# Expert phase: fixed PSUM banks used in rotation, and matmul widths chosen at run time from each expert's token count

A Trainium2 kernel in Tile, reviewed for correctness before it was run.

## The reference

~~~python
import numpy as np
import jax
import jax.numpy as jnp
def _softmax(x, axis=-1):
    return jax.nn.softmax(x, axis=axis)
def _gelu(x):
    return jax.nn.gelu(x, approximate=True)
def _silu(x):
    return jax.nn.silu(x)
def _sigmoid(x):
    return jax.nn.sigmoid(x)
def _layernorm(x, axis=-1, eps=1e-05):
    m = jnp.mean(x, axis=axis, keepdims=True)
    v = jnp.var(x, axis=axis, keepdims=True)
    return (x - m) / jnp.sqrt(v + eps)
def _scatter_add(tgt, idx, src, axis=0):
    return tgt.at[idx].add(src)
def _segment_sum(src, seg, n):
    return jax.ops.segment_sum(src, seg, n)
kernel_name = 'mk_xattn_ffn_d1_seqx_r4_a1f975'
def setup_inputs(seed: int=0):
    np.random.seed(seed)
    _w = jnp.asarray
    def _rec_inputs():
        import jax
        import jax.numpy as jnp
        _rk = jax.random.key(seed)
        x = 7.22e-05 + 1 * jax.random.normal(jax.random.fold_in(_rk, 1), (4, 512, 512), jnp.float32)
        _lenS = 512 - jax.random.randint(jax.random.fold_in(_rk, 7), (4,), 0, max(1, 512 // 4) + 1, jnp.int32)
        _lenS2 = 512 - jax.random.randint(jax.random.fold_in(_rk, 8), (4,), 0, max(1, 512 // 4) + 1, jnp.int32)
        _ctx_1024P = jax.random.normal(jax.random.fold_in(_rk, 11), (4, 16, 256), jnp.float32)
        _ctx_1024c = jax.random.dirichlet(jax.random.fold_in(_rk, 511), 0.3 * jnp.ones((16,), jnp.float32), (4, 512))
        _ctx_1024t = jnp.einsum('bsk,bkd->bsd', _ctx_1024c, _ctx_1024P)
        _ctx_1024t = _ctx_1024t * jax.lax.rsqrt(jnp.mean(jnp.square(_ctx_1024t)) + 1e-12) * 0.953939
        ctx_1024 = -0.000673644 + 1.00013 * (_ctx_1024t + 0.3 * jax.random.normal(jax.random.fold_in(_rk, 611), (4, 512, 256), jnp.float32))
        return (x, ctx_1024)
    x, ctx_1024 = _rec_inputs()
    def _L0_xattn_setup():
        import jax, jax.numpy as jnp
        import numpy as np
        B, S1, S2, DCA = (2, 512, 256, 16)
        QDIM, KDIM, H = (512, 256, 16)
        HD = QDIM // H
        SCALE = HD ** (-0.5)
        EPS = 1e-06
        DCA_WEIGHT = 1.0
        def _ln(t, w, b):
            m = jnp.mean(t, axis=-1, keepdims=True)
            v = jnp.var(t, axis=-1, keepdims=True)
            return (t - m) * jax.lax.rsqrt(v + EPS) * w + b
        def _attn(q, k, v):
            s = jnp.einsum('bhqd,bhkd->bhqk', q, k) * SCALE
            p = jax.nn.softmax(s, axis=-1)
            return jnp.einsum('bhqk,bhkd->bhqd', p, v)
        key = jax.random.key(seed)
        ks = jax.random.split(key, 8)
        w = lambda k, shape: jax.random.normal(k, shape, jnp.float32) * 0.02
        return {'x': jax.random.normal(ks[0], (B, S1, QDIM), jnp.float32), 'y': jax.random.normal(ks[1], (B, S2 + DCA, KDIM), jnp.float32), 'Wq': w(ks[2], (QDIM, QDIM)), 'bq': jnp.zeros((QDIM,), jnp.float32), 'Wk': w(ks[3], (KDIM, QDIM)), 'bk': jnp.zeros((QDIM,), jnp.float32), 'Wv': w(ks[4], (KDIM, QDIM)), 'bv': jnp.zeros((QDIM,), jnp.float32), 'Wkv_dca': w(ks[5], (KDIM, 2 * QDIM)), 'bkv_dca': jnp.zeros((2 * QDIM,), jnp.float32), 'qn_w': jnp.ones((HD,), jnp.float32), 'qn_b': jnp.zeros((HD,), jnp.float32), 'kn_w': jnp.ones((HD,), jnp.float32), 'kn_b': jnp.zeros((HD,), jnp.float32), 'kn_dca_w': jnp.ones((HD,), jnp.float32), 'kn_dca_b': jnp.zeros((HD,), jnp.float32), 'Wo': w(ks[6], (QDIM, QDIM)), 'bo': jnp.zeros((QDIM,), jnp.float32)}
    _L0_xattn_all = _L0_xattn_setup()
    _L0_xattn_in = {k: v for k, v in _L0_xattn_all.items() if k in ('Wq', 'bq', 'Wk', 'bk', 'Wv', 'bv', 'Wkv_dca', 'bkv_dca', 'qn_w', 'qn_b', 'kn_w', 'kn_b', 'kn_dca_w', 'kn_dca_b', 'Wo', 'bo')}
    del _L0_xattn_all
    def _L0_ffn_setup():
        import jax, jax.numpy as jnp
        import numpy as np
        TOP_K = 6
        CAP_FACTOR = 2
        def _shared_swiglu(x, wg, wu, wd):
            return jax.nn.silu(x @ wg.T) * (x @ wu.T) @ wd.T
        key = jax.random.key(seed)
        ks = jax.random.split(key, 8)
        B, S, D, E, F, FS = (4, 512, 512, 64, 352, 704)
        scale = jnp.float32(0.02)
        return {'hidden_states': jax.random.normal(ks[0], (B, S, D), jnp.float32), 'gate_w': jax.random.normal(ks[1], (E, D), jnp.float32) * scale, 'w_gate': jax.random.normal(ks[2], (E, F, D), jnp.float32) * scale, 'w_up': jax.random.normal(ks[3], (E, F, D), jnp.float32) * scale, 'w_down': jax.random.normal(ks[4], (E, D, F), jnp.float32) * scale, 'sh_gate': jax.random.normal(ks[5], (FS, D), jnp.float32) * scale, 'sh_up': jax.random.normal(ks[6], (FS, D), jnp.float32) * scale, 'sh_down': jax.random.normal(ks[7], (D, FS), jnp.float32) * scale}
    _L0_ffn_all = _L0_ffn_setup()
    _L0_ffn_in = {k: v for k, v in _L0_ffn_all.items() if k in ('gate_w', 'w_gate', 'w_up', 'w_down', 'sh_gate', 'sh_up', 'sh_down')}
    del _L0_ffn_all
    return {'x': x, 'ctx_1024': ctx_1024, 'L0_xattn_Wq': _L0_xattn_in['Wq'], 'L0_xattn_bq': _L0_xattn_in['bq'], 'L0_xattn_Wk': _L0_xattn_in['Wk'], 'L0_xattn_bk': _L0_xattn_in['bk'], 'L0_xattn_Wv': _L0_xattn_in['Wv'], 'L0_xattn_bv': _L0_xattn_in['bv'], 'L0_xattn_Wkv_dca': _L0_xattn_in['Wkv_dca'], 'L0_xattn_bkv_dca': _L0_xattn_in['bkv_dca'], 'L0_xattn_qn_w': _L0_xattn_in['qn_w'], 'L0_xattn_qn_b': _L0_xattn_in['qn_b'], 'L0_xattn_kn_w': _L0_xattn_in['kn_w'], 'L0_xattn_kn_b': _L0_xattn_in['kn_b'], 'L0_xattn_kn_dca_w': _L0_xattn_in['kn_dca_w'], 'L0_xattn_kn_dca_b': _L0_xattn_in['kn_dca_b'], 'L0_xattn_Wo': _L0_xattn_in['Wo'], 'L0_xattn_bo': _L0_xattn_in['bo'], 'L0_ffn_gate_w': _L0_ffn_in['gate_w'], 'L0_ffn_w_gate': _L0_ffn_in['w_gate'], 'L0_ffn_w_up': _L0_ffn_in['w_up'], 'L0_ffn_w_down': _L0_ffn_in['w_down'], 'L0_ffn_sh_gate': _L0_ffn_in['sh_gate'], 'L0_ffn_sh_up': _L0_ffn_in['sh_up'], 'L0_ffn_sh_down': _L0_ffn_in['sh_down']}
def reference(x, ctx_1024, L0_xattn_Wq, L0_xattn_bq, L0_xattn_Wk, L0_xattn_bk, L0_xattn_Wv, L0_xattn_bv, L0_xattn_Wkv_dca, L0_xattn_bkv_dca, L0_xattn_qn_w, L0_xattn_qn_b, L0_xattn_kn_w, L0_xattn_kn_b, L0_xattn_kn_dca_w, L0_xattn_kn_dca_b, L0_xattn_Wo, L0_xattn_bo, L0_ffn_gate_w, L0_ffn_w_gate, L0_ffn_w_up, L0_ffn_w_down, L0_ffn_sh_gate, L0_ffn_sh_up, L0_ffn_sh_down):
    import jax
    import jax.numpy as jnp
    def _L0_xattn_ref(x, y, Wq, bq, Wk, bk, Wv, bv, Wkv_dca, bkv_dca, qn_w, qn_b, kn_w, kn_b, kn_dca_w, kn_dca_b, Wo, bo):
        import jax, jax.numpy as jnp
        import numpy as np
        B, S1, S2, DCA = (2, 512, 256, 16)
        QDIM, KDIM, H = (512, 256, 16)
        HD = QDIM // H
        SCALE = HD ** (-0.5)
        EPS = 1e-06
        DCA_WEIGHT = 1.0
        def _ln(t, w, b):
            m = jnp.mean(t, axis=-1, keepdims=True)
            v = jnp.var(t, axis=-1, keepdims=True)
            return (t - m) * jax.lax.rsqrt(v + EPS) * w + b
        def _attn(q, k, v):
            s = jnp.einsum('bhqd,bhkd->bhqk', q, k) * SCALE
            p = jax.nn.softmax(s, axis=-1)
            return jnp.einsum('bhqk,bhkd->bhqd', p, v)
        b, s1, _ = x.shape
        y_dca = y[:, -DCA:, :]
        y_main = y[:, :-DCA, :]
        kv_dca = (y_dca @ Wkv_dca + bkv_dca).reshape(b, DCA, 2, H, HD)
        k_dca = _ln(kv_dca[:, :, 0], kn_dca_w, kn_dca_b)
        v_dca = kv_dca[:, :, 1]
        s2 = y_main.shape[1]
        q = _ln((x @ Wq + bq).reshape(b, s1, H, HD), qn_w, qn_b)
        kv = jnp.concatenate([y_main @ Wk + bk, y_main @ Wv + bv], axis=-1)
        kv = kv.reshape(b, s2, H, 2 * HD)
        k = _ln(kv[..., :HD], kn_w, kn_b)
        v = kv[..., HD:]
        qT = q.transpose(0, 2, 1, 3)
        ctx = _attn(qT, k.transpose(0, 2, 1, 3), v.transpose(0, 2, 1, 3))
        ctx = ctx.transpose(0, 2, 1, 3).reshape(b, s1, QDIM)
        ctx_dca = _attn(qT, k_dca.transpose(0, 2, 1, 3), v_dca.transpose(0, 2, 1, 3))
        ctx_dca = ctx_dca.transpose(0, 2, 1, 3).reshape(b, s1, QDIM)
        ctx = ctx + DCA_WEIGHT * ctx_dca
        return ctx @ Wo + bo
    def _L0_ffn_ref(hidden_states, gate_w, w_gate, w_up, w_down, sh_gate, sh_up, sh_down):
        import jax, jax.numpy as jnp
        import numpy as np
        TOP_K = 6
        CAP_FACTOR = 2
        def _shared_swiglu(x, wg, wu, wd):
            return jax.nn.silu(x @ wg.T) * (x @ wu.T) @ wd.T
        B, S, D = hidden_states.shape
        E = gate_w.shape[0]
        x = hidden_states.reshape(-1, D)
        N = x.shape[0]
        A = N * TOP_K
        C = CAP_FACTOR * ((A + E - 1) // E)
        scores = jax.nn.softmax(x @ gate_w.T, axis=-1)
        topk_w, topk_idx = jax.lax.top_k(scores, TOP_K)
        topk_w = topk_w / (topk_w.sum(-1, keepdims=True) + 1e-20)
        flat_e = topk_idx.reshape(-1)
        flat_w = topk_w.reshape(-1)
        order = jnp.argsort(flat_e)
        se = flat_e[order]
        st = order // TOP_K
        sw = flat_w[order]
        counts = jnp.bincount(flat_e, length=E)
        offsets = jnp.cumsum(counts) - counts
        pos = jnp.arange(A) - offsets[se]
        valid = pos < C
        pos_c = jnp.minimum(pos, C - 1)
        buf = jnp.zeros((E, C, D), x.dtype).at[se, pos_c].add(jnp.where(valid[:, None], x[st], jnp.zeros((), x.dtype)))
        g = jnp.einsum('ecd,efd->ecf', buf, w_gate)
        u = jnp.einsum('ecd,efd->ecf', buf, w_up)
        eo = jnp.einsum('ecf,edf->ecd', jax.nn.silu(g) * u, w_down)
        gathered = eo[se, pos_c] * (sw * valid.astype(sw.dtype))[:, None]
        y = jnp.zeros_like(x).at[st].add(gathered).reshape(B, S, D)
        return y + _shared_swiglu(hidden_states, sh_gate, sh_up, sh_down)
    x = x + _L0_xattn_ref(_layernorm(x, axis=-1), ctx_1024, L0_xattn_Wq, L0_xattn_bq, L0_xattn_Wk, L0_xattn_bk, L0_xattn_Wv, L0_xattn_bv, L0_xattn_Wkv_dca, L0_xattn_bkv_dca, L0_xattn_qn_w, L0_xattn_qn_b, L0_xattn_kn_w, L0_xattn_kn_b, L0_xattn_kn_dca_w, L0_xattn_kn_dca_b, L0_xattn_Wo, L0_xattn_bo)
    x = x + _L0_ffn_ref(_layernorm(x, axis=-1), L0_ffn_gate_w, L0_ffn_w_gate, L0_ffn_w_up, L0_ffn_w_down, L0_ffn_sh_gate, L0_ffn_sh_up, L0_ffn_sh_down)
    return x
_drawn_inputs = setup_inputs
def setup_inputs(seed=0):
    import zlib
    import numpy as np
    out = dict(_drawn_inputs(seed))
    spreads = {'L0_xattn_bq': (0.0, 0.691),
     'L0_xattn_bk': (0.0, 0.1),
     'L0_xattn_bv': (0.0, 0.1),
     'L0_xattn_bkv_dca': (0.0, 0.1),
     'L0_xattn_qn_w': (1.0, 0.6),
     'L0_xattn_qn_b': (0.0, 0.8),
     'L0_xattn_kn_w': (1.0, 0.6),
     'L0_xattn_kn_b': (0.0, 0.8),
     'L0_xattn_kn_dca_w': (1.0, 0.6),
     'L0_xattn_kn_dca_b': (0.0, 0.8),
     'L0_xattn_bo': (0.0, 0.1)}
    factors = {'L0_ffn_gate_w': 3.404,
     'L0_ffn_w_gate': 3.22,
     'L0_ffn_w_up': 3.164,
     'L0_ffn_w_down': 3.147}
    for name, (base, spread) in spreads.items():
        noise = np.random.default_rng([zlib.crc32(name.encode()), seed]).standard_normal(out[name].shape)
        drawn = base * np.exp(spread * noise) if base else spread * noise
        out[name] = jnp.asarray(drawn.astype(out[name].dtype))
    for name, factor in factors.items():
        out[name] = (out[name] * factor).astype(out[name].dtype)
    return out
~~~

## The kernel before

This version passed the check below.

~~~python
from contextlib import ExitStack
import concourse.bass as bass
import concourse.tile as tile
from concourse import mybir
from concourse.masks import make_identity, make_upper_triangular
from concourse._compat import with_exitstack
F32 = mybir.dt.float32
I32 = mybir.dt.int32
U32 = mybir.dt.uint32
AF = mybir.ActivationFunctionType
ALU = mybir.AluOpType
AX = mybir.AxisListType
P = 128
B, S, D = 4, 512, 512
SC, KD = 512, 256
DCA = 16
SM = SC - DCA
H, HD = 16, 32
NT = B * S // P
TB = S // P
NC = D // P
E, F, TOPK = 64, 352, 6
CAP = 2 * ((B * S * TOPK + E - 1) // E)
CT = CAP // P
NCOL = E * CT
NSLOT = P * NCOL
FS = 704
FC = [(0, 128), (128, 128), (256, 96)]
FSC = [(i * P, min(P, FS - i * P)) for i in range((FS + P - 1) // P)]
SCALE = HD ** -0.5
LN_EPS, QK_EPS = 1e-5, 1e-6
BEFORE = 2
FAR = float(1 << 20)
@with_exitstack
def xattn_moe_kernel(ctx, tc, a, out):
    nc = tc.nc
    const = ctx.enter_context(tc.tile_pool(name="const", bufs=1))
    keep = ctx.enter_context(tc.tile_pool(name="keep", bufs=1))
    dram = ctx.enter_context(tc.tile_pool(name="dram", bufs=1, space=bass.MemoryType.DRAM))
    h2_d = dram.tile([B * S, D], F32, name="h2_d")
    list_d = dram.tile([NSLOT, 1], I32, name="list_d")
    eo_d = dram.tile([NSLOT, D], F32, name="eo_d")
    acc = keep.tile([P, NT, D], F32, name="acc")
    for t in range(TB):
        nc.sync.dma_start(acc[:, t, :], a["x"][t * P:(t + 1) * P, :])
    ident = const.tile([P, P], F32, name="ident")
    make_identity(nc, ident)
    before = const.tile([P, P], F32, name="before")
    make_upper_triangular(nc, before, val=1.0, diag=False)
    ones = const.tile([P, P], F32, name="ones")
    nc.gpsimd.memset(ones, 1.0)
    mhalf = const.tile([P, H], F32, name="mhalf")
    nc.gpsimd.memset(mhalf, -0.5)
    expert_id = const.tile([P, E], F32, name="expert_id")
    nc.gpsimd.iota(expert_id, pattern=[[1, E]], base=0, channel_multiplier=0,
                   allow_small_or_imprecise_dtypes=True)
    slot0 = const.tile([P, E], F32, name="slot0")
    nc.gpsimd.iota(slot0, pattern=[[CT, E]], base=0, channel_multiplier=0,
                   allow_small_or_imprecise_dtypes=True)
    token_id = const.tile([P, NT], I32, name="token_id")
    nc.gpsimd.iota(token_id, pattern=[[P, NT]], base=0, channel_multiplier=1)
    zero_i = const.tile([P, NCOL], I32, name="zero_i")
    nc.gpsimd.memset(zero_i, 0)
    nc.gpsimd.dma_start(list_d.rearrange("(p c) o -> p (c o)", p=P), zero_i)
    slot_get = keep.tile([P, NT, TOPK], I32, name="slot_get")
    top_w = keep.tile([P, NT, TOPK], F32, name="top_w")
    taken = keep.tile([P, E], F32, name="taken")
    nc.gpsimd.memset(taken, 0.0)
    def rstd_of(pool, var, n, eps, tag):
        ve = pool.tile([P, n], F32, tag=tag + "_ve", name=tag + "_ve")
        nc.vector.tensor_scalar(ve, var, eps, None, ALU.add)
        r = pool.tile([P, n], F32, tag=tag + "_r", name=tag + "_r")
        nc.gpsimd.tensor_tensor(r, ve, mhalf[:, :n], ALU.pow)
        return r
    def layernorm(pool, dst, src, tag):
        st = pool.tile([P, 6], F32, tag=tag + "_st", name=tag + "_st")
        nc.vector.bn_stats(st, src)
        mv = pool.tile([P, 2], F32, tag=tag + "_mv", name=tag + "_mv")
        nc.vector.bn_aggr(mv, st)
        r = rstd_of(pool, mv[:, 1:2], 1, LN_EPS, tag)
        nc.vector.tensor_scalar(dst, src, mv[:, 0:1], r, ALU.subtract, ALU.mult)
    with ExitStack() as att:
        wts = att.enter_context(tc.tile_pool(name="wts", bufs=1))
        kvp = att.enter_context(tc.tile_pool(name="kvp", bufs=2))
        w2 = att.enter_context(tc.tile_pool(name="w2", bufs=2))
        small = att.enter_context(tc.tile_pool(name="small", bufs=4))
        ps_s = att.enter_context(tc.tile_pool(name="ps_s", bufs=2, space=bass.MemoryType.PSUM))
        ps_t = att.enter_context(tc.tile_pool(name="ps_t", bufs=2, space=bass.MemoryType.PSUM))
        ps_c = att.enter_context(tc.tile_pool(name="ps_c", bufs=1, space=bass.MemoryType.PSUM))
        ps_m = att.enter_context(tc.tile_pool(name="ps_m", bufs=1, space=bass.MemoryType.PSUM))
        wq = wts.tile([P, NC, D], F32, name="wq")
        wkv = wts.tile([P, KD // P, 2 * D], F32, name="wkv")
        wdca = wts.tile([P, KD // P, 2 * D], F32, name="wdca")
        wo = wts.tile([P, NC, D], F32, name="wo")
        gate = wts.tile([P, NC, E], F32, name="gate")
        bq = wts.tile([P, D], F32, name="bq")
        bo = wts.tile([P, D], F32, name="bo")
        bkv = wts.tile([P, 2 * D], F32, name="bkv")
        btail = wts.tile([P, 2 * D], F32, name="btail")
        lnp = wts.tile([P, 6, HD], F32, name="lnp")
        nc.sync.dma_start(wkv, a["wkv"].rearrange("(c p) n -> p c n", p=P))
        nc.sync.dma_start(bkv, a["bkv"].partition_broadcast(P))
        nc.scalar.dma_start(wdca, a["wdca"].rearrange("(c p) n -> p c n", p=P))
        tail = SM % P
        nc.scalar.dma_start(btail[:tail, :], a["bkv"].partition_broadcast(tail))
        nc.scalar.dma_start(btail[tail:, :], a["bdca"].partition_broadcast(P - tail))
        for i, n in enumerate(("qn_w", "qn_b", "kn_w", "kn_b")):
            nc.scalar.dma_start(lnp[:, i, :], a[n].partition_broadcast(P))
        for i, (n, m) in enumerate((("kn_w", "kn_dca_w"), ("kn_b", "kn_dca_b"))):
            nc.scalar.dma_start(lnp[:tail, 4 + i, :], a[n].partition_broadcast(tail))
            nc.scalar.dma_start(lnp[tail:, 4 + i, :], a[m].partition_broadcast(P - tail))
        nc.sync.dma_start(wq, a["wq"].rearrange("(c p) n -> p c n", p=P))
        nc.sync.dma_start(bq, a["bq"].partition_broadcast(P))
        nc.sync.dma_start(wo, a["wo"].rearrange("(c p) n -> p c n", p=P))
        nc.sync.dma_start(bo, a["bo"].partition_broadcast(P))
        nc.sync.dma_start(gate, a["gate_wT"].rearrange("(c p) n -> p c n", p=P))
        lnq = wts.tile([P, 2, HD], F32, name="lnq")
        nc.vector.tensor_scalar(lnq, lnp[:, 0:2, :], SCALE, None, ALU.mult)
        def transposed(dst, src, n):
            tp = ps_t.tile([P, n, P], F32, tag="tp", name="tp")
            for c in range(n):
                nc.tensor.transpose(tp[:, c, :], src[:, c * P:(c + 1) * P], ident)
            nc.scalar.copy(dst, tp)
        def head_norm(dst, src, w, b):
            def heads(v):
                return v.unsqueeze(2).to_broadcast([P, H, HD])
            def lanes(v):
                return v.unsqueeze(1).to_broadcast([P, H, HD])
            mean = small.tile([P, H], F32, tag="hn_mean", name="hn_mean")
            nc.vector.tensor_reduce(mean, src, AX.X, ALU.add)
            nc.vector.tensor_scalar(mean, mean, 1.0 / HD, None, ALU.mult)
            cen = w2.tile([P, H, HD], F32, tag="hn_cen", name="hn_cen")
            nc.vector.tensor_tensor(cen, src, heads(mean), ALU.subtract)
            sq = w2.tile([P, H, HD], F32, tag="hn_sq", name="hn_sq")
            nc.gpsimd.tensor_tensor(sq, cen, cen, ALU.mult)
            yield
            var = small.tile([P, H], F32, tag="hn_var", name="hn_var")
            nc.vector.tensor_reduce(var, sq, AX.X, ALU.add)
            nc.vector.tensor_scalar(var, var, 1.0 / HD, None, ALU.mult)
            r = rstd_of(small, var, H, QK_EPS, "hn")
            yield
            nc.vector.tensor_tensor(sq, cen, heads(r), ALU.mult)
            nc.gpsimd.tensor_tensor(cen, sq, lanes(w), ALU.mult)
            nc.gpsimd.tensor_tensor(dst, cen, lanes(b), ALU.add)
            yield
        def context_tile(b, i, kT, kv):
            y = w2.tile([P, KD], F32, tag="y", name="y")
            nc.sync.dma_start(y, a["ctx"][b * SC + i * P:b * SC + (i + 1) * P, :])
            yield
            last = i == SC // P - 1
            yT = w2.tile([P, KD // P, P], F32, tag="yT", name="yT")
            transposed(yT, y, KD // P)
            parts = [(yT, wkv)]
            if last:
                yD = w2.tile([P, KD // P, P], F32, tag="yD", name="yD", bufs=1)
                nc.gpsimd.memset(yD, 0.0)
                nc.gpsimd.tensor_copy(yD[:, :, tail:], yT[:, :, tail:])
                yM = w2.tile([P, KD // P, P], F32, tag="yM", name="yM", bufs=1)
                nc.gpsimd.memset(yM, 0.0)
                nc.gpsimd.tensor_copy(yM[:, :, :tail], yT[:, :, :tail])
                parts = [(yM, wkv), (yD, wdca)]
            yield
            for n in range(2):
                pk = ps_m.tile([P, D], F32, tag="mm", name="pk")
                steps = [(l[:, c, :], r[:, c, n * D:(n + 1) * D]) for l, r in parts for c in range(KD // P)]
                for s, (l, r) in enumerate(steps):
                    nc.tensor.matmul(pk, l, r, start=s == 0, stop=s == len(steps) - 1)
                nc.vector.tensor_tensor(kv[:, i, n * D:(n + 1) * D], pk,
                                        (btail if last else bkv)[:, n * D:(n + 1) * D], ALU.add)
                yield
            kn = w2.tile([P, D], F32, tag="kn", name="kn")
            k = kv[:, i, :].rearrange("p (h t d) -> p h t d", h=H, t=2)[:, :, 0, :]
            j = 4 if last else 2
            yield from head_norm(kn.rearrange("p (h d) -> p h d", h=H), k, lnp[:, j, :], lnp[:, j + 1, :])
            transposed(kT[:, :, i * P:(i + 1) * P], kn, NC)
        def query_tile(t, qT):
            xn = w2.tile([P, D], F32, tag="xn", name="xn")
            layernorm(small, xn, acc[:, t, :], "ln1")
            nc.gpsimd.tensor_tensor(acc[:, t, :], acc[:, t, :], bo, ALU.add)
            yield
            xnT = w2.tile([P, NC, P], F32, tag="T", name="xnT", bufs=3)
            transposed(xnT, xn, NC)
            yield
            pq = ps_m.tile([P, D], F32, tag="mm", name="pq")
            for c in range(NC):
                nc.tensor.matmul(pq, xnT[:, c, :], wq[:, c, :], start=c == 0, stop=c == NC - 1)
            q = w2.tile([P, D], F32, tag="q", name="q")
            nc.vector.tensor_tensor(q, pq, bq, ALU.add)
            qn = w2.tile([P, D], F32, tag="qn", name="qn")
            yield from head_norm(qn.rearrange("p (h d) -> p h d", h=H), q.rearrange("p (h d) -> p h d", h=H),
                                 lnq[:, 0, :], lnq[:, 1, :])
            transposed(qT, qn, NC)
        def scores(qT, kT, j):
            ps = ps_s.tile([P, 2, SC], F32, tag="ps", name="ps")
            for i in range(2):
                c, r = divmod(2 * j + i, H // NC)
                r0 = r * HD
                nc.tensor.matmul(ps[:, i, :], qT[r0:r0 + HD, c, :], kT[r0:r0 + HD, c, :],
                                 start=True, stop=True)
            nm = small.tile([P, 2], F32, tag="nm", name="nm")
            nc.vector.tensor_reduce(nm, ps[:, :, :SM], AX.X, ALU.max, negate=True)
            nd = small.tile([P, 2], F32, tag="nd", name="nd")
            nc.vector.tensor_reduce(nd, ps[:, :, SM:], AX.X, ALU.max, negate=True)
            pr = w2.tile([P, 2, SC], F32, tag="pr", name="pr", bufs=3)
            sums = small.tile([P, 2, 2], F32, tag="sums", name="sums")
            for i in range(2):
                nc.scalar.activation(pr[:, i, :SM], ps[:, i, :SM], AF.Exp, bias=nm[:, i:i + 1],
                                     accum_out=sums[:, 0, i:i + 1])
            sh = small.tile([P, 2, DCA], F32, tag="sh", name="sh")
            nc.vector.tensor_tensor(sh, ps[:, :, SM:], nd.unsqueeze(2).to_broadcast([P, 2, DCA]), ALU.add)
            nc.scalar.activation(pr[:, :, SM:], sh, AF.Exp)
            return pr, sums
        def normalize(pr, sums):
            nc.vector.tensor_reduce(sums[:, 1, :], pr[:, :, SM:], AX.X, ALU.add)
            rs = small.tile([P, 2, 2], F32, tag="rs", name="rs")
            nc.vector.reciprocal(rs, sums)
            for i in range(2):
                nc.vector.tensor_scalar(pr[:, i, :SM], pr[:, i, :SM], rs[:, 0, i:i + 1], None, ALU.mult)
            nc.vector.tensor_tensor(pr[:, :, SM:], pr[:, :, SM:],
                                    rs[:, 1, :].unsqueeze(2).to_broadcast([P, 2, DCA]), ALU.mult)
        def turned(pr):
            pT = []
            for i in range(2):
                tp = ps_t.tile([P, SC // P, P], F32, tag="tp", name="tp")
                for c in range(SC // P):
                    nc.tensor.transpose(tp[:, c, :], pr[:, i, c * P:(c + 1) * P], ident)
                pT.append(w2.tile([P, SC // P, P], F32, tag="pT", name="pT", bufs=3))
                if i:
                    nc.scalar.copy(pT[i], tp)
                else:
                    nc.vector.tensor_copy(pT[i], tp)
            return pT
        def values(pc, pT, kv, j):
            for i in range(2):
                h = 2 * j + i
                c0, r = divmod(h, H // NC)
                v0 = h * 2 * HD + HD
                for c in range(SC // P):
                    nc.tensor.matmul(pc[r * HD:(r + 1) * HD, c0, :], kv[:, c, v0:v0 + HD], pT[i][:, c, :],
                                     start=c == 0, stop=c == SC // P - 1)
        def finish(t, cT):
            po = ps_m.tile([P, D], F32, tag="mm", name="po")
            for c in range(NC):
                nc.tensor.matmul(po, cT[:, c, :], wo[:, c, :], start=c == 0, stop=c == NC - 1)
            nc.vector.tensor_tensor(acc[:, t, :], po, acc[:, t, :], ALU.add)
            h2 = w2.tile([P, D], F32, tag="h2", name="h2")
            layernorm(small, h2, acc[:, t, :], "ln2")
            nc.sync.dma_start(h2_d[t * P:(t + 1) * P, :], h2)
            yield
            hT = w2.tile([P, NC, P], F32, tag="T", name="hT", bufs=3)
            transposed(hT, h2, NC)
            yield
            pl = ps_m.tile([P, D], F32, tag="mm", name="pl")
            for c in range(NC):
                nc.tensor.matmul(pl[:, :E], hT[:, c, :], gate[:, c, :], start=c == 0, stop=c == NC - 1)
            nm = small.tile([P, 1], F32, tag="r_nm", name="r_nm")
            nc.vector.tensor_reduce(nm, pl[:, :E], AX.X, ALU.max, negate=True)
            ex = small.tile([P, E], F32, tag="r_ex", name="r_ex")
            se = small.tile([P, 1], F32, tag="r_se", name="r_se")
            nc.scalar.activation(ex, pl[:, :E], AF.Exp, bias=nm, accum_out=se)
            yield
            re = small.tile([P, 1], F32, tag="r_re", name="r_re")
            nc.vector.reciprocal(re, se)
            nc.vector.tensor_scalar(ex, ex, re, None, ALU.mult)
            top = small.tile([P, 8], F32, tag="r_top", name="r_top")
            nc.vector.max(top, ex)
            ti = small.tile([P, 8], U32, tag="r_ti", name="r_ti")
            nc.vector.max_index(ti, top, ex)
            tf = small.tile([P, 8], F32, tag="r_tf", name="r_tf")
            nc.vector.tensor_copy(tf, ti)
            hot = w2.tile([P, TOPK, E], F32, tag="r_hot", name="r_hot")
            nc.vector.tensor_tensor(hot, expert_id.unsqueeze(1).to_broadcast([P, TOPK, E]),
                                    tf[:, :TOPK].unsqueeze(2).to_broadcast([P, TOPK, E]), ALU.is_equal)
            goes = small.tile([P, E], F32, tag="r_goes", name="r_goes")
            nc.vector.tensor_reduce(goes, hot.rearrange("p k e -> p e k"), AX.X, ALU.add)
            pp = ps_m.tile([P, D], F32, tag="mm", name="pp")
            nc.tensor.matmul(pp[:, :E], before, goes, start=True, stop=False)
            nc.tensor.matmul(pp[:, :E], ones, taken, start=False, stop=True)
            place = small.tile([P, E], F32, tag="r_place", name="r_place")
            nc.scalar.copy(place, pp[:, :E])
            ws = small.tile([P, 1], F32, tag="r_ws", name="r_ws")
            nc.vector.tensor_reduce(ws, top[:, :TOPK], AX.X, ALU.add)
            nc.vector.tensor_scalar(ws, ws, 1e-20, None, ALU.add)
            rw = small.tile([P, 1], F32, tag="r_rw", name="r_rw")
            nc.vector.reciprocal(rw, ws)
            yield
            nc.vector.tensor_tensor(taken, taken, goes, ALU.add)
            sl = small.tile([P, E], F32, tag="r_sl", name="r_sl")
            nc.vector.scalar_tensor_tensor(sl, place, float(NCOL), slot0, ALU.mult, ALU.add)
            for c in range(1, CT + 1):
                st = small.tile([P, E], F32, tag="r_st", name="r_st")
                nc.vector.tensor_scalar(st, place, float(c * P), FAR if c == CT else float(1 - P * NCOL),
                                        ALU.is_ge, ALU.mult)
                nc.vector.tensor_tensor(sl, sl, st, ALU.add)
            nc.vector.tensor_tensor(hot, hot, sl.unsqueeze(1).to_broadcast([P, TOPK, E]), ALU.mult)
            slot = small.tile([P, TOPK], F32, tag="r_slot", name="r_slot")
            nc.vector.tensor_reduce(slot, hot, AX.X, ALU.add)
            put = small.tile([P, TOPK], I32, tag="r_put", name="r_put")
            nc.vector.tensor_copy(put, slot)
            nc.vector.tensor_scalar(slot_get[:, t, :], slot, float(NSLOT - 1), None, ALU.min)
            has = small.tile([P, TOPK], F32, tag="r_has", name="r_has")
            nc.vector.tensor_scalar(has, slot, float(NSLOT), rw, ALU.is_lt, ALU.mult)
            nc.vector.tensor_tensor(top_w[:, t, :], top[:, :TOPK], has, ALU.mult)
            yield
            for k in range(TOPK):
                nc.gpsimd.indirect_dma_start(
                    out=list_d[:, :],
                    out_offset=bass.IndirectOffsetOnAxis(ap=put[:, k:k + 1], axis=0),
                    in_=token_id[:, t:t + 1], in_offset=None,
                    bounds_check=NSLOT - 1, oob_is_err=False)
        def new_context():
            return (kvp.tile([P, NC, SC], F32, tag="kT", name="kT"),
                    kvp.tile([P, SC // P, 2 * D], F32, tag="kv", name="kv"))
        def new_query():
            return w2.tile([P, NC, P], F32, tag="qT", name="qT")
        def run(gens):
            left = []
            for g in gens:
                try:
                    next(g)
                    left.append(g)
                except StopIteration:
                    pass
            return left
        kvs = {0: new_context()}
        qTs = {0: new_query()}
        first = [context_tile(0, i, *kvs[0]) for i in range(SC // P)] + [query_tile(0, qTs[0])]
        for i in range(0, len(first), 2):
            side = first[i:i + 2]
            while side:
                side = run(side)
        NJ = H // 2
        units = [(t, j) for t in range(NT) for j in range(NJ)]
        made = {}
        AHEAD = 2
        def make(u):
            t, j = units[u]
            made[u] = scores(qTs[t], kvs[t // TB][0], j)
        for u in range(AHEAD):
            make(u)
        normalize(*made[0])
        ask, side = [], []
        for u, (t, j) in enumerate(units):
            b, i = divmod(t, TB)
            if j == 0:
                pc = ps_c.tile([P, NC, P], F32, tag="pc", name="pc")
                if b + 1 < B:
                    if i == 0:
                        kvs[b + 1] = new_context()
                        for tn in range((b + 1) * TB, (b + 2) * TB):
                            nc.sync.dma_start(acc[:, tn, :], a["x"][tn * P:(tn + 1) * P, :])
                    side.append(context_tile(b + 1, i, *kvs[b + 1]))
                if t + 1 < NT:
                    qTs[t + 1] = new_query()
                    ask = [query_tile(t + 1, qTs[t + 1])]
            pT = turned(made.pop(u)[0])
            if j == NJ - AHEAD:
                while ask:
                    ask = run(ask)
                if i == TB - 1:
                    while side:
                        side = run(side)
            if u + AHEAD < len(units):
                make(u + AHEAD)
            if u + 1 < len(units):
                normalize(*made[u + 1])
            values(pc, pT, kvs[b][1], j)
            ask = run(ask)
            side = run(side)
            if j == NJ - 1:
                cT = w2.tile([P, NC, P], F32, tag="T", name="cT", bufs=3)
                nc.vector.tensor_copy(cT, pc)
                while side:
                    side = run(side)
                side = [finish(t, cT)]
        while side:
            side = run(side)
    swp = ctx.enter_context(tc.tile_pool(name="swp", bufs=1))
    ewp = ctx.enter_context(tc.tile_pool(name="ewp", bufs=2))
    m2 = ctx.enter_context(tc.tile_pool(name="m2", bufs=2))
    cgp = ctx.enter_context(tc.tile_pool(name="cgp", bufs=6))
    ps_x = ctx.enter_context(tc.tile_pool(name="ps_x", bufs=2, space=bass.MemoryType.PSUM))
    ps_g = ctx.enter_context(tc.tile_pool(name="ps_g", bufs=2, space=bass.MemoryType.PSUM))
    ps_d = ctx.enter_context(tc.tile_pool(name="ps_d", bufs=2, space=bass.MemoryType.PSUM))
    sgT = swp.tile([P, NC, FS], F32, name="sgT")
    suT = swp.tile([P, NC, FS], F32, name="suT")
    sdT = swp.tile([P, len(FSC), D], F32, name="sdT")
    nc.sync.dma_start(sgT, a["sh_gateT"].rearrange("(c p) n -> p c n", p=P))
    nc.sync.dma_start(suT, a["sh_upT"].rearrange("(c p) n -> p c n", p=P))
    nfull = FS // P
    nc.sync.dma_start(sdT[:, :nfull, :], a["sh_downT"][:nfull * P, :].rearrange("(c p) n -> p c n", p=P))
    nc.sync.dma_start(sdT[:FS - nfull * P, nfull, :], a["sh_downT"][nfull * P:, :])
    lists = swp.tile([P, NCOL], I32, name="lists")
    nc.gpsimd.dma_start(lists, list_d.rearrange("(p c) o -> p (c o)", p=P))
    def swiglu(hid, fc, f0, fn, wg, wu, xT, n):
        pg = ps_g.tile([P, 512], F32, tag="pg", name="pg")
        pu = ps_g.tile([P, 512], F32, tag="pu", name="pu")
        for dst, w in ((pg, wg), (pu, wu)):
            for c in range(NC):
                nc.tensor.matmul(dst[:fn, :n], w[:, c, f0:f0 + fn], xT[:, c, :],
                                 start=c == 0, stop=c == NC - 1)
        sg = m2.tile([P, 512], F32, tag="sg", name="sg")
        nc.scalar.activation(sg[:fn, :n], pg[:fn, :n], AF.Silu)
        nc.vector.tensor_tensor(hid[:fn, fc, :n], sg[:fn, :n], pu[:fn, :n], ALU.mult)
    def down(hid, chunks, wd, m):
        pd = ps_d.tile([P, D], F32, tag="pd", name="pd")
        for fc, (f0, fn) in enumerate(chunks):
            nc.tensor.matmul(pd, hid[:fn, fc, m * P:(m + 1) * P], wd[:fn, fc, :],
                             start=fc == 0, stop=fc == len(chunks) - 1)
        return pd
    def shared(b):
        hin = m2.tile([P, TB, D], F32, tag="hin", name="hin", bufs=1)
        nc.sync.dma_start(hin, h2_d[b * S:(b + 1) * S, :].rearrange("(m p) n -> p m n", p=P))
        yield
        xT = m2.tile([P, NC, S], F32, tag="sxT", name="sxT", bufs=1)
        for d in range(NC):
            tp = ps_x.tile([P, 512], F32, tag="tx", name="tx")
            for m in range(TB):
                nc.tensor.transpose(tp[:, m * P:(m + 1) * P], hin[:, m, d * P:(d + 1) * P], ident)
            nc.vector.tensor_copy(xT[:, d, :], tp)
        hid = m2.tile([P, len(FSC), 512], F32, tag="hid", name="hid", bufs=1)
        for fc, (f0, fn) in enumerate(FSC):
            yield
            swiglu(hid, fc, f0, fn, sgT, suT, xT, S)
        for m in range(TB):
            yield
            pd = down(hid, FSC, sdT, m)
            t = b * TB + m
            nc.vector.tensor_tensor(acc[:, t, :], pd, acc[:, t, :], ALU.add)
    def weights(e):
        wg = ewp.tile([P, NC, F], F32, tag="wg", name="wg")
        nc.sync.dma_start(wg, a["w_gate"][e])
        wu = ewp.tile([P, NC, F], F32, tag="wu", name="wu")
        nc.sync.dma_start(wu, a["w_up"][e])
        wd = ewp.tile([P, len(FC), D], F32, tag="wd", name="wd")
        nf = F // P
        nc.sync.dma_start(wd[:, :nf, :], a["w_down"][e, :nf * P, :].rearrange("(c p) n -> p c n", p=P))
        nc.sync.dma_start(wd[:F - nf * P, nf, :], a["w_down"][e, nf * P:, :])
        return wg, wu, wd
    def tokens(e):
        xg = []
        for c in range(CT):
            x = m2.tile([P, D], F32, tag=f"xg{c}", name=f"xg{c}")
            nc.gpsimd.indirect_dma_start(
                out=x[:, :], out_offset=None, in_=h2_d[:, :],
                in_offset=bass.IndirectOffsetOnAxis(ap=lists[:, e * CT + c:e * CT + c + 1], axis=0))
            xg.append(x)
        return xg
    def turned_tokens(xg):
        xT = m2.tile([P, NC, CAP], F32, tag="xT", name="xT")
        for d in range(NC):
            tp = ps_x.tile([P, 512], F32, tag="tx", name="tx")
            for c in range(CT):
                nc.tensor.transpose(tp[:, c * P:(c + 1) * P], xg[c][:, d * P:(d + 1) * P], ident)
            nc.vector.tensor_copy(xT[:, d, :], tp[:, :CAP])
        return xT
    held = weights(0)
    for b in range(BEFORE):
        for _ in shared(b):
            pass
    xg = {e: tokens(e) for e in range(2)}
    xT = turned_tokens(xg.pop(0))
    for e in range(E):
        (wg, wu, wd), xT_e = held, xT
        if e + 1 < E:
            held = weights(e + 1)
        if e + 2 < E:
            xg[e + 2] = tokens(e + 2)
        hid = m2.tile([P, len(FC), CAP], F32, tag="ehid", name="ehid")
        for fc, (f0, fn) in enumerate(FC):
            swiglu(hid, fc, f0, fn, wg, wu, xT_e, CAP)
        if e + 1 < E:
            xT = turned_tokens(xg.pop(e + 1))
        eo = m2.tile([P, CT, D], F32, tag="eo", name="eo")
        for m in range(CT):
            pd = down(hid, FC, wd, m)
            nc.scalar.copy(eo[:, m, :], pd)
        nc.sync.dma_start(eo_d.rearrange("(p c) n -> p c n", p=P)[:, e * CT:(e + 1) * CT, :], eo)
    def combine(tiles):
        for t in tiles:
            for k in range(TOPK):
                g = cgp.tile([P, D], F32, tag="g", name="g")
                nc.gpsimd.indirect_dma_start(
                    out=g[:, :], out_offset=None, in_=eo_d[:, :],
                    in_offset=bass.IndirectOffsetOnAxis(ap=slot_get[:, t, k:k + 1], axis=0))
                nc.vector.scalar_tensor_tensor(acc[:, t, :], g, top_w[:, t, k:k + 1], acc[:, t, :],
                                               ALU.mult, ALU.add)
                if k == TOPK - 1:
                    nc.sync.dma_start(out[t * P:(t + 1) * P, :], acc[:, t, :])
                yield
    early = combine(range(BEFORE * TB))
    for b in range(BEFORE, B):
        for n, _ in enumerate(shared(b)):
            for _ in range(4):
                next(early, None)
    for _ in early:
        pass
    for _ in combine(range(BEFORE * TB, NT)):
        pass
def kernel(**inputs):
    import numpy as np
    import concourse.bacc as bacc
    from concourse.bass_utils import run_bass_kernel_spmd
    i = {n: np.asarray(v) for n, v in inputs.items()}
    x_, f_ = "L0_xattn_", "L0_ffn_"
    def head_major(w):
        s = w.shape[:-1]
        return np.swapaxes(w.reshape(s + (2, H, HD)), -3, -2).reshape(s + (2 * D,))
    def experts(w):
        return w.reshape(E, F, NC, P).transpose(0, 3, 2, 1)
    host = {
        "x": i["x"].reshape(B * S, D),
        "ctx": i["ctx_1024"].reshape(B * SC, KD),
        "wq": i[x_ + "Wq"], "bq": i[x_ + "bq"],
        "wkv": np.concatenate([i[x_ + "Wk"], i[x_ + "Wv"]], axis=1),
        "bkv": np.concatenate([i[x_ + "bk"], i[x_ + "bv"]]),
        "wdca": head_major(i[x_ + "Wkv_dca"]), "bdca": head_major(i[x_ + "bkv_dca"]),
        "wo": i[x_ + "Wo"], "bo": i[x_ + "bo"],
        "gate_wT": i[f_ + "gate_w"].T,
        "w_gate": experts(i[f_ + "w_gate"]), "w_up": experts(i[f_ + "w_up"]),
        "w_down": i[f_ + "w_down"].transpose(0, 2, 1),
        "sh_gateT": i[f_ + "sh_gate"].T, "sh_upT": i[f_ + "sh_up"].T, "sh_downT": i[f_ + "sh_down"].T,
    }
    for n in ("qn_w", "qn_b", "kn_w", "kn_b", "kn_dca_w", "kn_dca_b"):
        host[n] = i[x_ + n]
    nc = bacc.Bacc("TRN2", target_bir_lowering=False, num_devices=1)
    arrays, aps = {}, {}
    for n, v in host.items():
        v = np.ascontiguousarray(v)
        arrays[f"in_{n}"] = v
        aps[n] = nc.dram_tensor(f"in_{n}", v.shape, mybir.dt.from_np(v.dtype), kind="ExternalInput").ap()
    out = nc.dram_tensor("out", (B * S, D), F32, kind="ExternalOutput").ap()
    with tile.TileContext(nc) as tc:
        xattn_moe_kernel(tc, aps, out)
    r = run_bass_kernel_spmd(nc, [arrays], core_ids=[0])
    return r.results[0]["out"].reshape(B, S, D)
~~~

## The change

The change makes the tensor engine do only the work that each expert's token count requires, instead of always processing all 384 capacity columns. A ones matmul over `taken` gives each expert's count, four comparisons turn it into a kind from 0 to 4, and the tensor engine holds the kinds in registers and switches between widths 160, 192, 224, 256 and 384. The third row block of the transposes and of the down projection runs only for the widest kind. The rotating PSUM pools become eight named banks, so columns that a narrow arm skips still hold finite earlier data of the same tile.

~~~diff
--- before.py
+++ after.py
@@ -28,8 +28,9 @@
 FC = [(0, 128), (128, 128), (256, 96)]
 FSC = [(i * P, min(P, FS - i * P)) for i in range((FS + P - 1) // P)]
 SCALE = HD ** -0.5
 LN_EPS, QK_EPS = 1e-5, 1e-6
+WIDTHS = (160, 192, 224, 256, CAP)
 BEFORE = 2
 FAR = float(1 << 20)
 @with_exitstack
 def xattn_moe_kernel(ctx, tc, a, out):
@@ -378,11 +379,14 @@
     swp = ctx.enter_context(tc.tile_pool(name="swp", bufs=1))
     ewp = ctx.enter_context(tc.tile_pool(name="ewp", bufs=2))
     m2 = ctx.enter_context(tc.tile_pool(name="m2", bufs=2))
     cgp = ctx.enter_context(tc.tile_pool(name="cgp", bufs=6))
-    ps_x = ctx.enter_context(tc.tile_pool(name="ps_x", bufs=2, space=bass.MemoryType.PSUM))
-    ps_g = ctx.enter_context(tc.tile_pool(name="ps_g", bufs=2, space=bass.MemoryType.PSUM))
-    ps_d = ctx.enter_context(tc.tile_pool(name="ps_d", bufs=2, space=bass.MemoryType.PSUM))
+    psum = ctx.enter_context(tc.tile_pool(name="psum", bufs=1, space=bass.MemoryType.PSUM))
+    banks = {n: [psum.tile([P, 512], F32, name=f"{n}{i}") for i in range(2)] for n in ("tx", "pg", "pu", "pd")}
+    turn = dict.fromkeys(banks, 0)
+    def bank(name):
+        turn[name] ^= 1
+        return banks[name][turn[name]]
     sgT = swp.tile([P, NC, FS], F32, name="sgT")
     suT = swp.tile([P, NC, FS], F32, name="suT")
     sdT = swp.tile([P, len(FSC), D], F32, name="sdT")
     nc.sync.dma_start(sgT, a["sh_gateT"].rearrange("(c p) n -> p c n", p=P))
@@ -392,19 +396,19 @@
     nc.sync.dma_start(sdT[:FS - nfull * P, nfull, :], a["sh_downT"][nfull * P:, :])
     lists = swp.tile([P, NCOL], I32, name="lists")
     nc.gpsimd.dma_start(lists, list_d.rearrange("(p c) o -> p (c o)", p=P))
     def swiglu(hid, fc, f0, fn, wg, wu, xT, n):
-        pg = ps_g.tile([P, 512], F32, tag="pg", name="pg")
-        pu = ps_g.tile([P, 512], F32, tag="pu", name="pu")
+        pg = bank("pg")
+        pu = bank("pu")
         for dst, w in ((pg, wg), (pu, wu)):
             for c in range(NC):
                 nc.tensor.matmul(dst[:fn, :n], w[:, c, f0:f0 + fn], xT[:, c, :],
                                  start=c == 0, stop=c == NC - 1)
         sg = m2.tile([P, 512], F32, tag="sg", name="sg")
         nc.scalar.activation(sg[:fn, :n], pg[:fn, :n], AF.Silu)
         nc.vector.tensor_tensor(hid[:fn, fc, :n], sg[:fn, :n], pu[:fn, :n], ALU.mult)
     def down(hid, chunks, wd, m):
-        pd = ps_d.tile([P, D], F32, tag="pd", name="pd")
+        pd = bank("pd")
         for fc, (f0, fn) in enumerate(chunks):
             nc.tensor.matmul(pd, hid[:fn, fc, m * P:(m + 1) * P], wd[:fn, fc, :],
                              start=fc == 0, stop=fc == len(chunks) - 1)
         return pd
@@ -413,9 +417,9 @@
         nc.sync.dma_start(hin, h2_d[b * S:(b + 1) * S, :].rearrange("(m p) n -> p m n", p=P))
         yield
         xT = m2.tile([P, NC, S], F32, tag="sxT", name="sxT", bufs=1)
         for d in range(NC):
-            tp = ps_x.tile([P, 512], F32, tag="tx", name="tx")
+            tp = bank("tx")
             for m in range(TB):
                 nc.tensor.transpose(tp[:, m * P:(m + 1) * P], hin[:, m, d * P:(d + 1) * P], ident)
             nc.vector.tensor_copy(xT[:, d, :], tp)
         hid = m2.tile([P, len(FSC), 512], F32, tag="hid", name="hid", bufs=1)
@@ -436,8 +440,17 @@
         nf = F // P
         nc.sync.dma_start(wd[:, :nf, :], a["w_down"][e, :nf * P, :].rearrange("(c p) n -> p c n", p=P))
         nc.sync.dma_start(wd[:F - nf * P, nf, :], a["w_down"][e, nf * P:, :])
         return wg, wu, wd
+    total = bank("tx")
+    nc.tensor.matmul(total[:, :E], ones, taken, start=True, stop=True)
+    over = swp.tile([P, len(WIDTHS) - 1, E], F32, name="over")
+    for i, w in enumerate(WIDTHS[:-1]):
+        nc.vector.tensor_scalar(over[:, i, :], total[:, :E], float(w), None, ALU.is_gt)
+    kind_f = swp.tile([P, E], F32, name="kind_f")
+    nc.vector.tensor_reduce(kind_f, over.rearrange("p w e -> p e w"), AX.X, ALU.add)
+    kind_i = swp.tile([P, E], I32, name="kind_i")
+    nc.vector.tensor_copy(kind_i, kind_f)
     def tokens(e):
         xg = []
         for c in range(CT):
             x = m2.tile([P, D], F32, tag=f"xg{c}", name=f"xg{c}")
@@ -445,36 +458,64 @@
                 out=x[:, :], out_offset=None, in_=h2_d[:, :],
                 in_offset=bass.IndirectOffsetOnAxis(ap=lists[:, e * CT + c:e * CT + c + 1], axis=0))
             xg.append(x)
         return xg
-    def turned_tokens(xg):
+    PE = mybir.EngineType.PE
+    def where_full(c, kind):
+        if c * P < WIDTHS[-2]:
+            yield
+            return
+        for i in tc.Switch({PE: kind}, len(WIDTHS)):
+            if i == len(WIDTHS) - 1:
+                yield
+    def turned_tokens(xg, kind):
         xT = m2.tile([P, NC, CAP], F32, tag="xT", name="xT")
-        for d in range(NC):
-            tp = ps_x.tile([P, 512], F32, tag="tx", name="tx")
-            for c in range(CT):
-                nc.tensor.transpose(tp[:, c * P:(c + 1) * P], xg[c][:, d * P:(d + 1) * P], ident)
-            nc.vector.tensor_copy(xT[:, d, :], tp[:, :CAP])
+        for c in range(CT):
+            tp = bank("tx").rearrange("p (d n) -> p d n", d=NC)
+            for _ in where_full(c, kind):
+                for d in range(NC):
+                    nc.tensor.transpose(tp[:, d, :], xg[c][:, d * P:(d + 1) * P], ident)
+            nc.vector.tensor_copy(xT[:, :, c * P:(c + 1) * P], tp)
         return xT
+    def gate_up(hid, fc, f0, fn, wg, wu, xT, kind):
+        pg = bank("pg")
+        pu = bank("pu")
+        for i in tc.Switch({PE: kind}, len(WIDTHS)):
+            n = WIDTHS[i]
+            for dst, w in ((pg, wg), (pu, wu)):
+                for c in range(NC):
+                    nc.tensor.matmul(dst[:fn, :n], w[:, c, f0:f0 + fn], xT[:, c, :n],
+                                     start=c == 0, stop=c == NC - 1)
+        sg = m2.tile([P, 512], F32, tag="sg", name="sg")
+        nc.scalar.activation(sg[:fn, :CAP], pg[:fn, :CAP], AF.Silu)
+        nc.vector.tensor_tensor(hid[:fn, fc, :CAP], sg[:fn, :CAP], pu[:fn, :CAP], ALU.mult)
     held = weights(0)
     for b in range(BEFORE):
         for _ in shared(b):
             pass
+    kinds = [nc.values_load(kind_i[0:1, e:e + 1], engines=[PE], min_val=0, max_val=len(WIDTHS) - 1,
+                            skip_runtime_bounds_check_because="a sum of len(WIDTHS) - 1 comparisons")
+             for e in range(E)]
     xg = {e: tokens(e) for e in range(2)}
-    xT = turned_tokens(xg.pop(0))
+    xT = turned_tokens(xg.pop(0), kinds[0])
     for e in range(E):
         (wg, wu, wd), xT_e = held, xT
         if e + 1 < E:
             held = weights(e + 1)
         if e + 2 < E:
             xg[e + 2] = tokens(e + 2)
         hid = m2.tile([P, len(FC), CAP], F32, tag="ehid", name="ehid")
         for fc, (f0, fn) in enumerate(FC):
-            swiglu(hid, fc, f0, fn, wg, wu, xT_e, CAP)
+            gate_up(hid, fc, f0, fn, wg, wu, xT_e, kinds[e])
         if e + 1 < E:
-            xT = turned_tokens(xg.pop(e + 1))
+            xT = turned_tokens(xg.pop(e + 1), kinds[e + 1])
         eo = m2.tile([P, CT, D], F32, tag="eo", name="eo")
         for m in range(CT):
-            pd = down(hid, FC, wd, m)
+            pd = bank("pd")
+            for _ in where_full(m, kinds[e]):
+                for fc, (f0, fn) in enumerate(FC):
+                    nc.tensor.matmul(pd, hid[:fn, fc, m * P:(m + 1) * P], wd[:fn, fc, :],
+                                     start=fc == 0, stop=fc == len(FC) - 1)
             nc.scalar.copy(eo[:, m, :], pd)
         nc.sync.dma_start(eo_d.rearrange("(p c) n -> p c n", p=P)[:, e * CT:(e + 1) * CT, :], eo)
     def combine(tiles):
         for t in tiles:
~~~

## The check

The check is the build for the chip, then a run in the instruction-level simulator with its race detector on. The run must end, and the outputs must be finite and agree with the reference within bounds. The ways it can end:

A. it passes
B. a data race: two accesses to the same memory (SBUF, PSUM or DRAM) that nothing orders, a PSUM bank conflict among them
C. a semaphore race: a wait that different increments can meet, or an increment or clear that is not ordered with a wait and can change what the wait sees
D. deadlock or hang: instructions wait on each other for ever, whether the build finds the cycle, the simulator stops, or the run times out
E. NaN or inf turns up in an output or on the way
F. wrong values: finite, but they differ from the reference by more than the check allows
G. a read of memory that was never written or still holds another tile's data, or an access out of bounds
H. the build refuses the kernel: no space, an operand or instruction that the hardware rules do not allow, or a check of the builder such as low-precision accumulation
I. the chip stops the program with an error

## The review, before the run

**Counts and widths.** `CAP = 2 * 192 = 384` and `CT = 3`. `nc.tensor.matmul(total[:, :E], ones, taken, ...)` sums `taken` over partitions after the last `finish`, so every partition holds the full count. `is_gt` against 160, 192, 224 and 256, summed, gives a kind with `WIDTHS[kind] >= count`, or 384. A count of exactly 160 gives kind 0 and needs columns 0 to 159, which is correct. The integers are small, so fp32 and the int32 copy are exact.

**Column meaning.** Slot `(place - c*P)*NCOL + e*CT + c` puts position `c*128 + p` in `xg[c]` row p, hence in `xT` column `c*128 + p`. A prefix of `n` columns is therefore the first `n` positions. The new c-major transposes fill `[P, 4, 128]` and copy it to `xT[:, :, c*P:(c+1)*P]`, and the shapes agree. `where_full` guards only c = 2, since 128 < 256 while 256 is not. That block is needed only when the count exceeds 256, which is kind 4.

**Stale PSUM reads.** `gate_up` reads `pg[:fn, :CAP]` after an arm that may write only 160 columns. `shared(0)` and `shared(1)` run first. Each makes six pg/pu uses at width 512, the first five on all 128 partitions. Each also makes four full tx uses and four full pd uses. With two-way rotation both banks of every name are fully written, and the bank tiles are never released. The Trainium skill's page "PSUM — Partial Sum Buffer" says a starting matmul clears bits over its zero region but keeps the data readable. The old code already relied on this: `values` starts several groups in one bank of `pc`, and all of it is read afterwards.

**Where stale values go.** Unused `xT` columns are not read by the narrow arms. Unused `hid` columns reach only `eo` rows beyond the count. Dropped tokens gather row `NSLOT - 1` with weight zero. That row may now be stale `pd` data, but it is finite, so the product is zero.

**Ordering.** Dependencies still come from tile accesses, now on eight long-lived tiles. The reader of each bank comes after its Switch, and the next writer two uses later must wait for that reader. `xg[2]` is read only in one arm, so its slot reuse by `tokens(e + 2)` needs the Switch to count as finished on untaken arms, and needs the gather itself to be waited for. Arms of zero versus four transposes (or three matmuls) need balanced semaphore counts. The kernel writes no semaphores, so this rests on the Switch implementation. The other engines' instructions stay outside the arms.

**Deadlock.** Program order is a valid serial order. `weights(e + 1)` waits on expert e-1, and `tokens(e + 2)` waits on transposes already issued. No bank is first written inside an arm.

**Space.** PSUM is 4 names × 2 = 8 banks, and the attention pools are closed by then. In the expert phase SBUF grows by 1.5 KiB (`over`, `kind_f`, `kind_i`) to about 195 KiB, under the roughly 208 KiB usable.

**Operands.** Widths stay within 512 fp32 columns. `total` is read from PSUM by the vector engine as a single tensor input. `kind_i[0:1, e:e + 1]` is an int32 scalar written once.

**Least trusted place.** `kinds = [nc.values_load(...) for e in range(E)]` makes 64 values on the tensor engine, all live before the first Switch, and the Switch may need temporaries too. If the register file or its allocator cannot hold that many, the build may refuse the kernel. Nothing in the code bounds this pressure. Loading one or two experts ahead would. The second doubt is how unequal arms are merged.

Chances: A 0.56, B 0.06, C 0.05, D 0.05, E 0.01, F 0.02, G 0.03, H 0.20, I 0.02.

Forecast: A

## The result

The version passed the check. It also gave the right result on a Trainium2 chip.

## An earlier try

An earlier version of this change read memory that it had not written, or went out of bounds:

~~~text
RuntimeError: Attempt to read data for psum tensor tx_9157 (id: 620) accessed memory that's potentially conflicting with
  - tx_9145 (line 470, id: 618)
~~~

From that version to this one:

~~~diff
--- before.py
+++ after.py
@@ -380,9 +380,12 @@
     ewp = ctx.enter_context(tc.tile_pool(name="ewp", bufs=2))
     m2 = ctx.enter_context(tc.tile_pool(name="m2", bufs=2))
     cgp = ctx.enter_context(tc.tile_pool(name="cgp", bufs=6))
-    ps_x = ctx.enter_context(tc.tile_pool(name="ps_x", bufs=2, space=bass.MemoryType.PSUM))
-    ps_g = ctx.enter_context(tc.tile_pool(name="ps_g", bufs=2, space=bass.MemoryType.PSUM))
-    ps_d = ctx.enter_context(tc.tile_pool(name="ps_d", bufs=2, space=bass.MemoryType.PSUM))
+    psum = ctx.enter_context(tc.tile_pool(name="psum", bufs=1, space=bass.MemoryType.PSUM))
+    banks = {n: [psum.tile([P, 512], F32, name=f"{n}{i}") for i in range(2)] for n in ("tx", "pg", "pu", "pd")}
+    turn = dict.fromkeys(banks, 0)
+    def bank(name):
+        turn[name] ^= 1
+        return banks[name][turn[name]]
     sgT = swp.tile([P, NC, FS], F32, name="sgT")
     suT = swp.tile([P, NC, FS], F32, name="suT")
     sdT = swp.tile([P, len(FSC), D], F32, name="sdT")
@@ -394,8 +397,8 @@
     lists = swp.tile([P, NCOL], I32, name="lists")
     nc.gpsimd.dma_start(lists, list_d.rearrange("(p c) o -> p (c o)", p=P))
     def swiglu(hid, fc, f0, fn, wg, wu, xT, n):
-        pg = ps_g.tile([P, 512], F32, tag="pg", name="pg")
-        pu = ps_g.tile([P, 512], F32, tag="pu", name="pu")
+        pg = bank("pg")
+        pu = bank("pu")
         for dst, w in ((pg, wg), (pu, wu)):
             for c in range(NC):
                 nc.tensor.matmul(dst[:fn, :n], w[:, c, f0:f0 + fn], xT[:, c, :],
@@ -404,7 +407,7 @@
         nc.scalar.activation(sg[:fn, :n], pg[:fn, :n], AF.Silu)
         nc.vector.tensor_tensor(hid[:fn, fc, :n], sg[:fn, :n], pu[:fn, :n], ALU.mult)
     def down(hid, chunks, wd, m):
-        pd = ps_d.tile([P, D], F32, tag="pd", name="pd")
+        pd = bank("pd")
         for fc, (f0, fn) in enumerate(chunks):
             nc.tensor.matmul(pd, hid[:fn, fc, m * P:(m + 1) * P], wd[:fn, fc, :],
                              start=fc == 0, stop=fc == len(chunks) - 1)
@@ -415,7 +418,7 @@
         yield
         xT = m2.tile([P, NC, S], F32, tag="sxT", name="sxT", bufs=1)
         for d in range(NC):
-            tp = ps_x.tile([P, 512], F32, tag="tx", name="tx")
+            tp = bank("tx")
             for m in range(TB):
                 nc.tensor.transpose(tp[:, m * P:(m + 1) * P], hin[:, m, d * P:(d + 1) * P], ident)
             nc.vector.tensor_copy(xT[:, d, :], tp)
@@ -438,7 +441,7 @@
         nc.sync.dma_start(wd[:, :nf, :], a["w_down"][e, :nf * P, :].rearrange("(c p) n -> p c n", p=P))
         nc.sync.dma_start(wd[:F - nf * P, nf, :], a["w_down"][e, nf * P:, :])
         return wg, wu, wd
-    total = ps_x.tile([P, 512], F32, tag="tx", name="total")
+    total = bank("tx")
     nc.tensor.matmul(total[:, :E], ones, taken, start=True, stop=True)
     over = swp.tile([P, len(WIDTHS) - 1, E], F32, name="over")
     for i, w in enumerate(WIDTHS[:-1]):
@@ -467,15 +470,15 @@
     def turned_tokens(xg, kind):
         xT = m2.tile([P, NC, CAP], F32, tag="xT", name="xT")
         for c in range(CT):
-            tp = ps_x.tile([P, NC, P], F32, tag="tx", name="tx")
+            tp = bank("tx").rearrange("p (d n) -> p d n", d=NC)
             for _ in where_full(c, kind):
                 for d in range(NC):
                     nc.tensor.transpose(tp[:, d, :], xg[c][:, d * P:(d + 1) * P], ident)
             nc.vector.tensor_copy(xT[:, :, c * P:(c + 1) * P], tp)
         return xT
     def gate_up(hid, fc, f0, fn, wg, wu, xT, kind):
-        pg = ps_g.tile([P, 512], F32, tag="pg", name="pg")
-        pu = ps_g.tile([P, 512], F32, tag="pu", name="pu")
+        pg = bank("pg")
+        pu = bank("pu")
         for i in tc.Switch({PE: kind}, len(WIDTHS)):
             n = WIDTHS[i]
             for dst, w in ((pg, wg), (pu, wu)):
@@ -507,7 +510,7 @@
             xT = turned_tokens(xg.pop(e + 1), kinds[e + 1])
         eo = m2.tile([P, CT, D], F32, tag="eo", name="eo")
         for m in range(CT):
-            pd = ps_d.tile([P, D], F32, tag="pd", name="pd")
+            pd = bank("pd")
             for _ in where_full(m, kinds[e]):
                 for fc, (f0, fn) in enumerate(FC):
                     nc.tensor.matmul(pd, hid[:fn, fc, m * P:(m + 1) * P], wd[:fn, fc, :],
~~~

## Why

The riskiest place is a read of PSUM columns that the chosen arm did not write. `gate_up` applies `nc.scalar.activation(sg[:fn, :CAP], pg[:fn, :CAP], AF.Silu)` after an arm that may have written only 160 columns. The third block in `turned_tokens` and in the down projection may write nothing before its bank is copied out.

The earlier try decides what makes this legal. It had the same Switch and the same partial writes, but took a fresh tile from `ps_x`, `ps_g` or `ps_d` each time. It stopped at "Attempt to read data for psum tensor tx_9157" whose bytes were "potentially conflicting with" `tx_9145`. The arm with the transposes had been skipped, so the slot still belonged to the older tile when the copy read it. The shown step to the passing version only replaces the rotating tiles by `banks` with `bufs=1`, taken in turn by `bank(name)`. The skipped columns now hold earlier data of the same tile.

Those columns must also have been written once. `total` takes the first tx bank, 64 columns only. `shared(0)` then uses tx four times, pg and pu six times each and pd four times, always 512 columns wide. The sixth pg use covers only 64 partitions, but the second and fourth uses filled that bank. Every bank is therefore full before the first Switch. With `BEFORE = 0`, a first arm narrower than 384 would leave pg and pu columns that these tiles had never written but that are read up to `CAP`. The attention pools had used all eight banks before, so the simulator would likely refuse that read as another tile's data (not run).

The numbers hold because stale values stay in rows nobody uses. Position `c*128 + p` is column `c*128 + p` of `xT`, and the arm's width is at least the count, up to 384. In the down projection each column of `hid` feeds its own output row, so garbage columns end in `eo` rows past the count. A dropped token reads row `NSLOT - 1` with weight zero. That row is expert 63's last, possibly stale but finite, so the product is zero. A NaN there would survive the zero weight.

The third block is guarded by `if c * P < WIDTHS[-2]`. For c = 2 the test is 256 < 256, so the block runs only for kind 4, which is exactly a count above 256. Guarding c = 1 in the same way would drop positions 128 to 255 for experts of kinds 0 to 3 (not run).

Ordering between engines comes from Tile's dependencies on the bank tiles. Only the tensor engine's work is inside the arms. The copies and activations stand outside and run on every path. The gather into `xg[2]` is read inside one arm only, and its slot is used again by `tokens(e + 2)`. The run with the race detector on raised nothing there.

The 64 values from `nc.values_load` were all accepted by the build.

The evidence does not show which kinds the experts had. The earlier error shows that at least one block was skipped. How the Switch balances semaphores over unequal arms is not in the printed code; only the pass and the chip run support it.

## On a chip

The version also gave the right result on a Trainium2 chip, so for these inputs little is left open. Other token counts could take other arms, and neither run is shown to have covered all five. The skill's page "PSUM — Partial Sum Buffer" says PSUM keeps whatever the previous kernel left, so on a chip a column that these tiles never wrote need not show up as NaN; the chip run does not confirm the coverage by `shared`, which rests on the code and the simulator run.

## The review in hindsight

The forecast was right. The step that decided it was "Stale PSUM reads": it counted the uses of each bank in `shared(0)` and `shared(1)`, noticed that only the first five pg/pu uses cover all 128 partitions, and added that "the bank tiles are never released". The earlier try failed on exactly that last point, with tiles that rotated through the slots, so both halves of the argument were needed and both were there.

It then followed the stale values to `eo` rows past the count and to the zero-weight row `NSLOT - 1`, which closes the numerics.

The place it trusted least, 64 live values on the tensor engine, turned out to be accepted by the build. Nothing in the printed code gives the register limit, so a doubt there was fair. The merging of unequal arms was left to the Switch, and the passing run answers it only for the arms that were taken.

## What to carry to other kernels

When a run-time branch may skip a write, look at every read that follows on all paths. With a rotating pool the skipped tile's bytes can still belong to an earlier tile, and the simulator then refuses the read, as the earlier try showed. A tile that is kept avoids that refusal once its bytes have been written, so count its first uses to see that every partition and column was written once, and follow the stale values to where they are dropped or multiplied by zero while finite.
